# A change to a kernel

A Trainium2 kernel in raw Bass. Each change is traced through the code before it is run; then its result is given, and at the end why.

## The inputs

The reference program's inputs, by name, type and shape:

~~~text
x: float32 [4096, 128]
adj: float32 [4096, 4096]
L0_gnn_kernel: float32 [128, 128]
L0_gnn_bias: float32 [128]
L0_gnn_beta: float32 [4096]
L1_gnn_W: float32 [128, 256]
L1_gnn_b: float32 [128]
L2_gnn_W: float32 [128, 128]
L2_gnn_b: float32 [128]
L2_gnn_gamma: float32 [128]
L2_gnn_beta: float32 [128]
L3_gnn_W_self: float32 [128, 128]
L3_gnn_W_neigh: float32 [128, 128]
~~~

## The kernel

This version passes the check below. Parts that the changes do not touch are left out, as marked.

~~~python
from contextlib import ExitStack
import concourse.bass as bass
from concourse import mybir
NODES, FEATURES, LAYERS = 4096, 128, 4
P = 128
QUADRANTS, QUAD = 4, 32
CHUNK = 512
CHUNKS = NODES // CHUNK
TILE_COLUMNS = 512
TILES = NODES // TILE_COLUMNS
QUAD_COLUMNS = TILE_COLUMNS // QUADRANTS
GROUPS = CHUNK // QUAD
BLOCKS = NODES // P
PAIRS = BLOCKS // 2
TILE_PAIRS = PAIRS // TILES
ROW_BLOCKS = CHUNK // P
QUARTERED = [0, 1, 2, 4, 5, 6]
QUARTERS = len(QUARTERED)
FIRST_RING = 4
SPLIT_RING, NATIVE_RING = 6, 2
RING = SPLIT_RING + NATIVE_RING
PART_RING = 3
SPLIT = [1, 2, 3, 4, 6, 7, 8, 9, 11, 12, 13, 14]
SPLITS = len(SPLIT)
VECTOR_LOW = {3: 5, 12: 14}
GPSIMD_LOW = [n for n in SPLIT if n not in VECTOR_LOW]
NATIVE = [n for n in range(PAIRS) if n not in SPLIT]
DEGREE, CONCAT, BATCHNORM, SAGE = range(4)
OPERANDS_AFTER = {7: (0, 1), 11: (2, 3), 14: (4, 5)}
FIRST_OPERANDS = [(0, 1), (2, 3), (4, 5, 6)]
HIGH_BEFORE, HIGH_AFTER = (1, 2, 3), [(), (4,), (6, 7), (8,), (9, 11), (12,), (13,), (14,)]
TURNED_BEFORE, TURNED_AFTER = (5, 8), [(), (8,), (9,), (10, 11), (12,), (13,), (14,), (15,)]
EPS = 1e-5
SLOPE = 0.2
LOAD = 16 * QUADRANTS
LOOPS = 16 * (1 + ROW_BLOCKS)
CONSTANTS = 16 * 9
def is_number(value):
    return isinstance(value, int)
def slot_of(layer, n):
    if layer == 0:
        return n % FIRST_RING
    if n in SPLIT:
        return SPLIT.index(n) % SPLIT_RING
    return SPLIT_RING + NATIVE.index(n) % NATIVE_RING
def gnn_layers(nc, x, adj, w_degree, bias_degree, self_loop, w_concat, bias_concat, w_batch, bias_batch,
               gamma, shift_batch, w_self, w_neighbour, out):
    f32, f32r = mybir.dt.float32, mybir.dt.float32r
    ACT, ALU, AXIS = mybir.ActivationFunctionType, mybir.AluOpType, mybir.AxisListType
    ds = bass.ds
    adj_tiles = adj.rearrange("(c g r) (t q f) -> c t q r g f", g=GROUPS, r=QUAD, q=QUADRANTS, t=TILES)
    x_by_chunk = x.rearrange("(c q b j) d -> c q j b d", q=QUADRANTS, b=ROW_BLOCKS, j=QUAD)
    loops_by_block = self_loop.rearrange("(c q b j) -> b c q j", q=QUADRANTS, b=ROW_BLOCKS, j=QUAD)
    out_by_chunk = out.rearrange("(c q b j) d -> c q j b d", q=QUADRANTS, b=ROW_BLOCKS, j=QUAD)
    with ExitStack() as ctx:
        def sbuf(name, shape, dtype=f32):
            return ctx.enter_context(nc.sbuf_tensor(name, shape, dtype))
        def psum(name, shape):
            return ctx.enter_context(nc.psum_tensor(name, shape, f32))
        def sem(name):
            return ctx.enter_context(nc.semaphore(name))
        raw = sbuf("raw", [P, TILES, GROUPS, QUAD_COLUMNS])
        turned = sbuf("turned", [P, RING, 2, CHUNK])
        high = sbuf("high", [P, PART_RING, 2, CHUNK], f32r)
        low = sbuf("low", [P, PART_RING, 2, CHUNK], f32r)
        x_rows = sbuf("x_rows", [P, BLOCKS, FEATURES])
        x_blocks = sbuf("x_blocks", [P, BLOCKS, FEATURES])
        x_high = sbuf("x_high", [P, SPLITS, 2, FEATURES], f32r)
        x_low = sbuf("x_low", [P, SPLITS, 2, FEATURES], f32r)
        x_chunk = sbuf("x_chunk", [P, ROW_BLOCKS, FEATURES])
# ... lines 71 to 126 left out
        def half_of(t):
            return halves[QUARTERED.index(t) % 2 if t in QUARTERED else 2]
        def quarter_of(t):
            return quarters[QUARTERED.index(t) % 2]
# ... lines 131 to 138 left out
        pair_turned, pair_used = sem("pair_turned"), sem("pair_used")
# ... lines 140 to 158 left out
        def _(sp):
            def load(layer, c, t):
                k = CHUNKS * layer + c
                if not (is_number(k) and k == 0):
                    if layer == DEGREE or is_number(c) and c == 0 and layer == CONCAT:
                        sp.wait_ge(tile_summed, TILES * (k - 1) + t + 1)
                    else:
                        sp.wait_ge(pair_turned, PAIRS * (k - 1) + TILE_PAIRS * (t + 1))
                for q in (0, 2, 1, 3):
                    lanes = slice(QUAD * q, QUAD * (q + 1))
                    if is_number(c):
                        source = adj_tiles[c, t, q]
                    else:
                        source = adj_tiles[ds(c, 1), t, q].rearrange("a r g f -> (a r) g f")
                    sp.dma_start(raw[lanes, t, :, :], source).then_inc(tile_loaded[t], 16)
            def store(c):
                sp.wait_ge(x_normed, CHUNKS * SAGE + c + 1)
                for q in range(QUADRANTS):
                    if is_number(c):
                        target = out_by_chunk[c, q]
                    else:
                        target = out_by_chunk[ds(c, 1), q].rearrange("a j b d -> (a j) b d")
                    sp.dma_start(target, x_rows[QUAD * q:QUAD * (q + 1), ds(ROW_BLOCKS * c, ROW_BLOCKS), :],
                                 ).then_inc(stored, 16)
# ... lines 183 to 197 left out
            sp.wait_ge(stored, 16 * QUADRANTS * CHUNKS)
        @block.gpsimd
        def _(pool):
            nc.gpsimd.memset(ident[:, :], 0.0).then_inc(bits_made, 1)
            nc.gpsimd.memset(fold[:, :, :], 0.0).then_inc(bits_made, 1)
            pool.wait_ge(bits_made, 2)
            nc.gpsimd.affine_select(out=ident[:, :], in_=ident[:, :], compare_op=ALU.not_equal, fill=1.0,
                                    base=0, pattern=[[-1, P]], channel_multiplier=1).then_inc(identity_made, 1)
            pool.wait_ge(identity_made, 1)
            nc.gpsimd.memset(ones[:, :], 1.0).then_inc(ones_made, 1)
            quadrants = ident[:, :].rearrange("p (q j) -> p q j", q=QUADRANTS)
            for q in range(QUADRANTS):
                nc.gpsimd.tensor_tensor(fold[:, :, :], fold[:, :, :],
                                        quadrants[:, q:q + 1, :].to_broadcast([P, QUADRANTS, QUAD]),
                                        ALU.add).then_inc(identity_made, 1)
                pool.wait_ge(identity_made, q + 2)
            def fold_half(c, t):
                pool.wait_ge(tile_loaded[t], LOAD * (c + 1))
                if t in QUARTERED:
                    i = QUARTERED.index(t)
                    if not (is_number(c) and c == 0 and i < 2):
                        pool.wait_ge(quarter_folded, QUARTERS * c + i - 1)
                elif not (is_number(c) and c == 0 and t < TILES // 2):
                    pool.wait_ge(tile_summed, TILES * c + t - TILES // 2 + 1)
                nc.gpsimd.tensor_tensor(half_of(t), raw[:, t, :, 0:QUAD_COLUMNS // 2],
                                        raw[:, t, :, QUAD_COLUMNS // 2:QUAD_COLUMNS],
                                        ALU.add).then_inc(half_folded, 1)
            def fold_quarter(c, t):
                i = QUARTERED.index(t)
                pool.wait_ge(half_folded, TILES * c + t + 1)
                if i >= 2:
                    pool.wait_ge(tile_summed, TILES * c + QUARTERED[i - 2] + 1)
                elif not (is_number(c) and c == 0):
                    pool.wait_ge(tile_summed, TILES * (c - 1) + QUARTERED[i - 2] + 1)
                nc.gpsimd.tensor_tensor(quarter_of(t), half_of(t)[:, :, 0:QUAD_COLUMNS // 4],
                                        half_of(t)[:, :, QUAD_COLUMNS // 4:QUAD_COLUMNS // 2],
                                        ALU.add).then_inc(quarter_folded, 1)
            def fold_tile(c, t):
                fold_half(c, t)
                if t - 1 in QUARTERED:
                    fold_quarter(c, t - 1)
            def low_part(layer, c, n):
                s = SPLIT.index(n)
                pool.wait_ge(high_ready, SPLITS * (CHUNKS * (layer - 1) + c) + s + 1)
                nc.gpsimd.tensor_tensor(low[:, s % PART_RING], turned[:, slot_of(layer, n)],
                                        high[:, s % PART_RING].bitcast(f32),
                                        ALU.subtract).then_inc(low_ready, 1)
            def low_operand(layer, n):
                s = SPLIT.index(n)
                pool.wait_ge(operand_high, PAIRS * (layer - 1) + n + 1)
                nc.gpsimd.tensor_tensor(x_low[:, s], x_rows[:, 2 * n:2 * n + 2, :], x_high[:, s].bitcast(f32),
                                        ALU.subtract).then_inc(operand_low, 1)
            def add_residual(m):
                pool.wait_ge(leaky_done, m + 1)
                rows = summed[m % 3][:, :, :]
                nc.gpsimd.tensor_tensor(rows, rows, x_rows[:, ROW_BLOCKS * m:ROW_BLOCKS * (m + 1), :],
                                        ALU.add).then_inc(residual_added, 1)
            def low_operands(layer, *chunks):
                for n in SPLIT:
                    if n // TILE_PAIRS in chunks:
                        low_operand(layer, n)
            for t in range(TILES):
                fold_tile(0, t)
            with pool.Fori(1, CHUNKS - 1) as c:
# ... lines 262 to 267 left out
            pool.wait_ge(constants_loaded, CONSTANTS)
            nc.gpsimd.tensor_tensor(w3_self[:, :], w3_self[:, :], ident[:, :], ALU.add).then_inc(self_made, 1)
            for layer in range(1, LAYERS):
                if layer - 1 != BATCHNORM:
                    for n in GPSIMD_LOW:
                        low_part(layer, 0, n)
                        if n == 11:
                            low_operands(layer, CHUNKS - 1)
                else:
                    for n in HIGH_BEFORE:
                        if n in GPSIMD_LOW:
                            low_part(layer, 0, n)
                    add_residual(0)
                    add_residual(1)
                    for m in range(CHUNKS):
                        if m + 2 < CHUNKS:
                            add_residual(m + 2)
                        low_operands(layer, m)
                        for n in HIGH_AFTER[m]:
                            if n in GPSIMD_LOW:
                                low_part(layer, 0, n)
                with pool.Fori(1, CHUNKS - 1) as c:
                    for n in GPSIMD_LOW:
                        low_part(layer, c, n)
                for n in GPSIMD_LOW:
                    low_part(layer, CHUNKS - 1, n)
                    if layer < BATCHNORM and n in OPERANDS_AFTER:
                        low_operands(layer + 1, *OPERANDS_AFTER[n])
                if layer < BATCHNORM:
                    low_operands(layer + 1, CHUNKS - 2)
        @block.scalar
        def _(act):
            def lanes(q):
                return slice(QUAD * q, QUAD * (q + 1))
            act.wait_ge(tile_loaded[1], LOAD)
            for b in range(ROW_BLOCKS):
                act.dma_start(new[CHUNKS * b:CHUNKS * (b + 1), 2, :].rearrange("c (q j) -> c q j", q=QUADRANTS),
                              loops_by_block[b]).then_inc(loops_loaded, 16)
            act.dma_start(w1, w_concat).then_inc(loops_loaded, 16)
            def load_constants():
                loads = [(w0[:, :], w_degree), (w2[:, :], w_batch), (w3_self[:, :], w_self),
                         (w3_neighbour[:, :], w_neighbour),
                         (bias0[:, 0, :], bias_degree.partition_broadcast(P)),
                         (bias1[:, 0, :], bias_concat.partition_broadcast(P))]
                loads += [(to[:, :], a.rearrange("(p a) -> p a", a=1))
                          for to, a in ((bias2, bias_batch), (gamma2, gamma), (beta2, shift_batch))]
                assert CONSTANTS == 16 * len(loads)
                for to, a in loads:
                    act.dma_start(to, a).then_inc(constants_loaded, 16)
            def high_part(layer, c, n):
                s = SPLIT.index(n)
                k = CHUNKS * layer + c
                act.wait_ge(pair_turned, PAIRS * k + n + 1)
                if s >= PART_RING:
                    act.wait_ge(pair_used, PAIRS * k + SPLIT[s - PART_RING] + 1)
                elif not (is_number(k) and k == CHUNKS):
                    act.wait_ge(pair_used, PAIRS * (k - 1) + SPLIT[s - PART_RING] + 1)
                nc.scalar.activation(high[:, s % PART_RING], turned[:, slot_of(layer, n)],
                                     ACT.Copy).then_inc(high_ready, 1)
            def copy_agg(layer, c, parity):
                e = CHUNKS * layer + c
                act.wait_ge(pair_used, PAIRS * (e + 1))
                by_block = agg[:, ds(parity, 1), :].rearrange("p a (q b j) -> p (a b) q j", q=QUADRANTS, b=ROW_BLOCKS)
                if layer == BATCHNORM:
                    to = all_agg_t[:, ds(c, 1), :].rearrange("p a (b q j) -> p (a b) q j", q=QUADRANTS, b=ROW_BLOCKS)
                else:
                    to = agg_t[:, :].rearrange("p (b q j) -> p b q j", q=QUADRANTS, b=ROW_BLOCKS)
                nc.scalar.activation(to, by_block, ACT.Copy).then_inc(agg_copied, 1)
            def stage_chunk(layer, c):
                e = CHUNKS * layer + c
                if layer == DEGREE:
                    if is_number(c) and c == 0:
                        act.wait_ge(identity_made, 1)
                    else:
                        act.wait_ge(loops_added, c)
                else:
                    before = 0 if layer == CONCAT else CHUNKS
                    if is_number(c) and c == 0 and layer == CONCAT:
                        act.wait_ge(loops_added, CHUNKS)
                    else:
                        act.wait_ge(chunk_turned, before + c)
                    act.wait_ge(x_normed, e - CHUNKS + 1)
                nc.scalar.activation(x_chunk[:, :, :], x_rows[:, ds(ROW_BLOCKS * c, ROW_BLOCKS), :],
                                     ACT.Copy).then_inc(chunk_staged, 1)
                if layer == DEGREE:
                    for b in range(ROW_BLOCKS):
                        made = nc.scalar.activation(loops[:, b, :], ident[:, :], ACT.Copy,
                                                    scale=loop_rows[:, ds(ROW_BLOCKS * c + b, 1)])
                    made.then_inc(loops_made, 1)
            def copy_chunk_t(layer, c):
                n = (0 if layer == CONCAT else CHUNKS) + c
                act.wait_ge(chunk_turned, n + 1)
                act.wait_ge(y_done, CHUNKS * layer + c)
                nc.scalar.activation(x_chunk_t[:, :], x_turned[:, :], ACT.Copy).then_inc(chunk_t_copied, 1)
            def copy_degrees(c):
                act.wait_ge(degree_done, c + 1)
                for q in range(QUADRANTS):
                    done = nc.scalar.activation(row_degrees[lanes(q), :],
                                                sums[lanes(q), ROW_BLOCKS * q:ROW_BLOCKS * (q + 1)], ACT.Copy)
                done.then_inc(degree_copied, 1)
            def by_degree(layer, c):
                inverse = inv_looped if layer == DEGREE else inv_degree
                if layer == DEGREE:
                    act.wait_ge(inv_ready, c + 1)
                act.wait_ge(y_done, CHUNKS * layer + c + 1)
                for b in range(ROW_BLOCKS):
                    at = b if layer == DEGREE else ds(ROW_BLOCKS * c + b, 1)
                    scale = inverse[:, b:b + 1] if layer == DEGREE else inverse[:, at]
                    done = nc.scalar.activation(new[:, b, :], y_rows[:, b, :], ACT.Copy, scale=scale)
                done.then_inc(y_scaled, 1)
            def root(layer, c, parity=0):
                act.wait_ge(var_ready, CHUNKS * layer + c + 1)
                nc.scalar.activation(std[:, parity, :], var_eps[:, parity, :], ACT.Sqrt).then_inc(std_ready, 1)
            def normalize(layer, c, rows, parity=0):
                act.wait_ge(norm_ready, CHUNKS * layer + c + 1)
                for b in range(ROW_BLOCKS):
                    to = x_rows[:, ds(ROW_BLOCKS * c + b, 1), :].rearrange("p a d -> p (a d)")
                    done = nc.scalar.activation(to, rows[:, b, :], ACT.Identity, scale=rstd[:, parity, b:b + 1],
                                                bias=minus_mean[:, parity, b:b + 1])
                done.then_inc(x_normed, 1)
            def high_operands(layer, *chunks):
                for m in chunks:
                    act.wait_ge(x_normed, CHUNKS * (layer - 1) + m + 1)
                    act.wait_ge(pair_used, PAIRS * (CHUNKS * layer - 1) + TILE_PAIRS * (m + 1))
                    for n in range(TILE_PAIRS * m, TILE_PAIRS * (m + 1)):
                        to = x_high[:, SPLIT.index(n)] if n in SPLIT else x_blocks[:, 2 * n:2 * n + 2, :]
                        nc.scalar.activation(to, x_rows[:, 2 * n:2 * n + 2, :], ACT.Copy).then_inc(operand_high, 1)
            for m in range(CHUNKS):
# ... lines 396 to 412 left out
                stage_chunk(DEGREE, c)
                copy_degrees(c - 1)
                by_degree(DEGREE, c - 1)
                root(DEGREE, c - 1)
                normalize(DEGREE, c - 1, new)
            copy_agg(DEGREE, CHUNKS - 2, 0)
            stage_chunk(DEGREE, CHUNKS - 1)
            copy_degrees(CHUNKS - 2)
            by_degree(DEGREE, CHUNKS - 2)
            high_operands(CONCAT, *FIRST_OPERANDS[0])
            root(DEGREE, CHUNKS - 2)
            high_operands(CONCAT, *FIRST_OPERANDS[1])
            normalize(DEGREE, CHUNKS - 2, new)
            high_operands(CONCAT, *FIRST_OPERANDS[2])
            def chunk(layer, c, before):
                first = is_number(c) and c == 0
                last = is_number(c) and not first and layer < BATCHNORM
                last_c = CHUNKS - 1 if first else c - 1
                root_at, norm_at = (11, 12) if before == DEGREE else (9, 11)
                for n in SPLIT:
                    high_part(layer, c, n)
                    if n == 2:
                        copy_agg(before, last_c, 1 if first else (c + 1) % 2)
                        if layer in (CONCAT, SAGE):
                            stage_chunk(layer, c)
                    if n == 6 and before == DEGREE:
                        copy_degrees(last_c)
                    if n == 6 and before in (DEGREE, SAGE):
                        by_degree(before, last_c)
                    if n == root_at and before != BATCHNORM:
                        root(before, last_c)
                    if n == norm_at and before != BATCHNORM:
                        normalize(before, last_c, new)
                    if n == norm_at and first:
                        high_operands(layer, CHUNKS - 1)
                    if last and n in OPERANDS_AFTER:
                        high_operands(layer + 1, *OPERANDS_AFTER[n])
                if layer in (CONCAT, SAGE):
                    copy_chunk_t(layer, c)
                if last:
                    high_operands(layer + 1, CHUNKS - 2)
            for layer in (CONCAT, BATCHNORM):
                chunk(layer, 0, layer - 1)
                with act.Fori(1, CHUNKS - 1) as c:
                    chunk(layer, c, layer)
                chunk(layer, CHUNKS - 1, layer)
            high_part(SAGE, 0, HIGH_BEFORE[0])
            copy_agg(BATCHNORM, CHUNKS - 1, 1)
            for n in HIGH_BEFORE[1:]:
                high_part(SAGE, 0, n)
            act.wait_ge(bn_var_ready, 1)
            nc.scalar.activation(bn_std[:, :], bn_var_eps[:, :], ACT.Sqrt).then_inc(bn_std_ready, 1)
            def copy_h(m):
                act.wait_ge(h_done, m + 1)
                nc.scalar.activation(summed[m % 3][:, :, :], h_rows[:, m % 2], ACT.Copy).then_inc(h_copied, 1)
# ... lines 468 to 470 left out
            for m in range(CHUNKS):
# ... lines 472 to 475 left out
                if m + 3 < CHUNKS:
                    copy_h(m + 3)
                for n in HIGH_AFTER[m]:
                    high_part(SAGE, 0, n)
            stage_chunk(SAGE, 0)
            copy_chunk_t(SAGE, 0)
            with act.Fori(1, CHUNKS) as c:
                chunk(SAGE, c, SAGE)
            copy_agg(SAGE, CHUNKS - 1, 1)
            by_degree(SAGE, CHUNKS - 1)
            root(SAGE, CHUNKS - 1)
            normalize(SAGE, CHUNKS - 1, new)
        @block.vector
        def _(dve):
            def turn(layer, c, n):
                k = CHUNKS * layer + c
                t, at = n // TILE_PAIRS, 2 * QUAD * (n % TILE_PAIRS)
                if n % TILE_PAIRS == 0:
                    dve.wait_ge(tile_loaded[t], LOAD * (k + 1))
                if layer == DEGREE:
                    if not (is_number(k) and k == 0 and n < FIRST_RING):
                        dve.wait_ge(pair_used, PAIRS * k + n - FIRST_RING + 1)
                else:
                    ring, kind = (SPLIT_RING, SPLIT) if n in SPLIT else (NATIVE_RING, NATIVE)
                    i = kind.index(n)
                    if i >= ring:
                        dve.wait_ge(pair_used, PAIRS * k + kind[i - ring] + 1)
                    elif is_number(k) and k == CHUNKS:
                        if slot_of(layer, n) < FIRST_RING:
                            dve.wait_ge(pair_used, PAIRS * k - FIRST_RING + slot_of(layer, n) + 1)
                    else:
                        dve.wait_ge(pair_used, PAIRS * (k - 1) + kind[i - ring] + 1)
                nc.vector.transpose(turned[:, slot_of(layer, n)].rearrange("p b (g r) -> p g b r", g=GROUPS),
                                    raw[:, t, :, at:at + 2 * QUAD].rearrange("p g (b j) -> p g b j", b=2),
                                    ).then_inc(pair_turned, 1)
            def low_part(layer, c, n):
                s = SPLIT.index(n)
                dve.wait_ge(high_ready, SPLITS * (CHUNKS * (layer - 1) + c) + s + 1)
                nc.vector.tensor_tensor(low[:, s % PART_RING], turned[:, slot_of(layer, n)],
                                        high[:, s % PART_RING].bitcast(f32),
                                        ALU.subtract).then_inc(vector_low_ready, 1)
            def sum_tile(c, t):
                dve.wait_ge(pair_turned, PAIRS * c + TILE_PAIRS * (t + 1))
                if t in QUARTERED:
                    dve.wait_ge(quarter_folded, QUARTERS * c + QUARTERED.index(t) + 1)
                else:
                    dve.wait_ge(half_folded, TILES * c + t + 1)
                if t == 0 and not is_number(c):
                    dve.wait_ge(rows_summed, c)
                nc.vector.tensor_reduce(row_parts[:, :, t], quarter_of(t) if t in QUARTERED else half_of(t),
                                        AXIS.X, ALU.add).then_inc(tile_summed, 1)
            def sum_rows(c):
                dve.wait_ge(tile_summed, TILES * (c + 1))
                if not is_number(c):
                    dve.wait_ge(degree_done, c)
                nc.vector.tensor_reduce(row_sums[:, :], row_parts[:, :, :], AXIS.X, ALU.add).then_inc(rows_summed, 1)
            statistics_steps, refine_steps = 2, 4
            norm_steps = statistics_steps + refine_steps
# ... lines 534 to 537 left out
            def stepper(base):
                done = [0]
                def step(instruction):
                    done[0] += 1
                    instruction.then_inc(vector_step, 1)
                    dve.wait_ge(vector_step, base + done[0])
                return step, done
            def row_statistics(rows, step, parity=0):
                for b in range(ROW_BLOCKS):
                    last = nc.vector.bn_stats(stats[:, parity, b, :], rows[:, b, :])
                step(last)
            def row_variances(step, parity=0):
                nc.vector.memset(var_eps[:, parity, :], EPS)
                for b in range(ROW_BLOCKS):
                    last = nc.vector.bn_aggr(mean_var[:, parity, b, :], stats[:, parity, b, :])
                step(last)
                nc.vector.tensor_tensor(var_eps[:, parity, :], mean_var[:, parity, :, 1], var_eps[:, parity, :],
                                        ALU.add).then_inc(var_ready, 1)
            def refine(step, r, root_of, square, scratch):
                step(nc.vector.reciprocal(r, root_of))
                step(nc.vector.scalar_tensor_tensor(out=scratch, in0=r, scalar=-0.5, in1=square,
                                                    op0=ALU.mult, op1=ALU.mult))
                step(nc.vector.tensor_tensor(scratch, scratch, r, ALU.mult))
                step(nc.vector.scalar_tensor_tensor(out=r, in0=scratch, scalar=1.5, in1=r,
                                                    op0=ALU.add, op1=ALU.mult))
            def norm_factors(e, step, parity=0):
                dve.wait_ge(std_ready, e + 1)
                refine(step, rstd[:, parity, :], std[:, parity, :], var_eps[:, parity, :], newton[:, parity, :])
                nc.vector.scalar_tensor_tensor(out=minus_mean[:, parity, :], in0=mean_var[:, parity, :, 0],
                                               scalar=-1.0, in1=rstd[:, parity, :], op0=ALU.mult,
                                               op1=ALU.mult).then_inc(norm_ready, 1)
            def epilogue(layer, c):
# ... lines 570 to 572 left out
                def invert():
                    blocks = ds(ROW_BLOCKS * c, ROW_BLOCKS)
                    dve.wait_ge(degree_copied, c + 1)
                    step(nc.vector.tensor_tensor(degree[:, :], row_degrees[:, :], loop_rows[:, blocks], ALU.add))
                    nc.vector.reciprocal(inv_looped[:, :], degree[:, :]).then_inc(inv_ready, 1)
                    dve.wait_ge(inv_ready, c + 1)
                    step(nc.vector.tensor_scalar(degree[:, :], row_degrees[:, :], 1.0, None, ALU.max))
                    step(nc.vector.reciprocal(inv_degree[:, blocks], degree[:, :]))
                def combine():
                    if layer == DEGREE:
# ... lines 583 to 587 left out
                        step(nc.vector.tensor_tensor(new[:, :, :], new[:, :, :], rows, ALU.add))
                    elif layer == CONCAT:
                        dve.wait_ge(y_done, e + 1)
                        nc.vector.tensor_tensor(new[:, :, :], y_rows,
# ... lines 592 to 594 left out
                        step(nc.vector.scalar_tensor_tensor(out=new[:, :, :], in0=new[:, :, :], scalar=0.0,
                                                            in1=rows, op0=ALU.max, op1=ALU.add))
                    elif layer == BATCHNORM:
                        dve.wait_ge(y_done, e + 1)
                        nc.vector.bn_stats(bn_stats[:, ds(c, 1), :].rearrange("p a n -> p (a n)"),
# ... lines 600 to 603 left out
                def statistics():
                    if layer == SAGE:
                        dve.wait_ge(y_read, e + 1)
                    if layer != BATCHNORM:
                        row_statistics(new, step)
                def variances():
                    if layer != BATCHNORM:
                        row_variances(step)
                def factors():
                    if layer != BATCHNORM:
                        norm_factors(e, step)
                        assert done[0] == steps_of[layer], (layer, done[0])
                return (invert if layer == DEGREE else None), combine, statistics, variances, factors
            def chunk(layer, c, before, last_c):
                invert, *parts = epilogue(before, last_c) if before is not None else [None]
                at = (9, 10, 11, 12)
                for n in range(PAIRS):
                    turn(layer, c, n)
                    if before == DEGREE and n in (1, 3):
                        sum_tile(last_c, TILES - 2 + n // TILE_PAIRS)
                        if n == 3:
                            sum_rows(last_c)
                    if n == at[0] - 2 and invert:
                        invert()
                    if n in at and parts:
                        parts[at.index(n)]()
                    for pair, after in VECTOR_LOW.items():
                        if layer != DEGREE and n == after:
                            low_part(layer, c, pair)
                    if layer == DEGREE and n >= 5 and n % TILE_PAIRS == 1:
                        sum_tile(c, n // TILE_PAIRS - 2)
# ... lines 635 to 640 left out
            for layer in (CONCAT, BATCHNORM):
                chunk(layer, 0, layer - 1, CHUNKS - 1)
                with dve.Fori(1, CHUNKS) as c:
                    chunk(layer, c, layer, c - 1)
            for n in range(TURNED_BEFORE[0]):
                turn(SAGE, 0, n)
            _, combine, _, _, _ = epilogue(BATCHNORM, CHUNKS - 1)
# ... lines 648 to 654 left out
            step(nc.vector.tensor_tensor(bn_mean[:, :], bias2[:, :], bn_mean[:, :], ALU.subtract))
            turn(SAGE, 0, TURNED_BEFORE[0])
            dve.wait_ge(bn_std_ready, 1)
            refine(step, bn_rstd[:, :], bn_std[:, :], bn_var_eps[:, :], bn_newton[:, :])
# ... lines 659 to 662 left out
            step(nc.vector.tensor_tensor(bn_shift[:, :], bn_shift[:, :], beta2[:, :], ALU.add))
            nc.vector.tensor_scalar(shift_diag, ident[:, :], bn_shift[:, 0:1], None, ALU.mult,
                                    ).then_inc(shift_ready, 1)
            dve.wait_ge(scale_spread, 1)
            nc.vector.tensor_tensor(w2_scaled, sums[:, 0:FEATURES], w2[:, :], ALU.mult).then_inc(weights_scaled, 1)
            def leaky(m):
                dve.wait_ge(h_copied, m + 1)
                rows = summed[m % 3][:, :, :]
                nc.vector.scalar_tensor_tensor(out=rows, in0=h_rows[:, m % 2], scalar=SLOPE, in1=rows,
                                               op0=ALU.mult, op1=ALU.max).then_inc(leaky_done, 1)
            def chunk_statistics(m):
                dve.wait_ge(residual_added, m + 1)
                row_statistics(summed[m % 3], step, m % 2)
                row_variances(step, m % 2)
            for n in range(TURNED_BEFORE[0] + 1, TURNED_BEFORE[1]):
                turn(SAGE, 0, n)
            leaky(0)
            leaky(1)
            low_part(SAGE, 0, 3)
            chunk_statistics(0)
            for m in range(CHUNKS):
                norm_factors(CHUNKS * BATCHNORM + m, step, m % 2)
                if m + 2 < CHUNKS:
                    leaky(m + 2)
                if m + 1 < CHUNKS:
                    chunk_statistics(m + 1)
                for n in TURNED_AFTER[m]:
                    turn(SAGE, 0, n)
            low_part(SAGE, 0, 12)
            assert first_step[BATCHNORM] + done[0] == first_step[SAGE], done[0]
            with dve.Fori(1, CHUNKS) as c:
                chunk(SAGE, c, SAGE, c - 1)
            for part in epilogue(SAGE, CHUNKS - 1)[1:]:
                part()
        @block.tensor
        def _(pe):
            def multiply(layer, c, n):
                k = CHUNKS * layer + c
                first = is_number(c) and c == 0
                into = agg[:, 0, :] if first else agg[:, ds(c % 2, 1), :].rearrange("p a n -> p (a n)")
                if layer == DEGREE or n not in SPLIT:
                    operands = x_blocks
                    if first and layer == DEGREE:
                        operands = x_rows
                        if n % TILE_PAIRS == 0:
                            pe.wait_ge(rows_loaded[n // TILE_PAIRS], LOAD)
                    elif first and layer > DEGREE:
                        pe.wait_ge(operand_high, PAIRS * (layer - 1) + n + 1)
                    pe.wait_ge(pair_turned, PAIRS * k + n + 1)
                    for b in range(2):
                        last = nc.tensor.matmul(into, operands[:, 2 * n + b, :], turned[:, slot_of(layer, n), b, :],
                                                start=n == 0 and b == 0, stop=n == PAIRS - 1 and b == 1)
                else:
                    s = SPLIT.index(n)
                    if first:
                        pe.wait_ge(operand_low, SPLITS * (layer - 1) + s + 1)
                    pe.wait_ge(high_ready, SPLITS * (k - CHUNKS) + s + 1)
                    for b in range(2):
                        for part in (x_high[:, s], x_low[:, s]):
                            nc.tensor.matmul(into, part[:, b, :], high[:, s % PART_RING, b, :],
                                             start=False, stop=False)
                    if n in GPSIMD_LOW:
                        pe.wait_ge(low_ready, len(GPSIMD_LOW) * (k - CHUNKS) + GPSIMD_LOW.index(n) + 1)
                    else:
                        pe.wait_ge(vector_low_ready, len(VECTOR_LOW) * (k - CHUNKS) + list(VECTOR_LOW).index(n) + 1)
                    for b in range(2):
                        last = nc.tensor.matmul(into, x_high[:, s, b, :], low[:, s % PART_RING, b, :],
                                                start=False, stop=False)
                last.then_inc(pair_used, 1)
            def place_loops():
                pe.wait_ge(loops_loaded, LOOPS)
                pe.wait_ge(identity_made, 1)
                nc.tensor.transpose(sums[:, 0:BLOCKS], loops_raw,
                                    ident[0:BLOCKS, 0:BLOCKS]).then_inc(loops_placed, 1)
            def own_rows(layer, c):
                if layer == DEGREE:
                    into = agg[:, ds(c % 2, 1), :].rearrange("p a (q b j) -> p (a b) q j", q=QUADRANTS, b=ROW_BLOCKS)
                    if is_number(c) and c == 0:
                        pe.wait_ge(identity_made, 1 + QUADRANTS)
                        pe.wait_ge(ones_made, 1)
                        for a in range(2):
                            last = nc.tensor.transpose(x_turned[:, FEATURES * a:FEATURES * (a + 1)],
                                                       w1[:, FEATURES * a:FEATURES * (a + 1)], ident[:, :])
                        last.then_inc(w1_turned, 1)
                    pe.wait_ge(loops_made, c + 1)
                    for b in range(ROW_BLOCKS):
                        last = nc.tensor.matmul(into[:, b], x_chunk[:, b, :],
                                                loops[:, b, :].rearrange("p (q j) -> p q j", q=QUADRANTS),
                                                start=False, stop=False)
                    last.then_inc(loops_added, 1)
                elif layer != BATCHNORM:
                    pe.wait_ge(chunk_staged, CHUNKS * (1 if layer == CONCAT else 2) + c + 1)
                    before = (0 if layer == CONCAT else CHUNKS) + c
                    if not (is_number(before) and before == 0):
                        pe.wait_ge(chunk_t_copied, before)
                    else:
                        pe.wait_ge(w1_copied, 1)
                    for b in range(ROW_BLOCKS):
                        last = nc.tensor.transpose(x_turned[:, P * b:P * (b + 1)], x_chunk[:, b, :], ident[:, :])
                    last.then_inc(chunk_turned, 1)
            def weights(layer, c):
                e = CHUNKS * layer + c
                if layer == DEGREE:
                    pe.wait_ge(rows_summed, c + 1)
                    nc.tensor.matmul(sums[:, 0:GROUPS], fold[:, :, :].rearrange("p u j -> p (u j)"), row_sums[:, :],
                                     start=True, stop=True).then_inc(degree_done, 1)
                pe.wait_ge(agg_copied, e + 1)
                if is_number(e) and e > 0 and c == CHUNKS - 1 and layer == SAGE:
                    pe.wait_ge(y_read, e)
                if layer in (CONCAT, SAGE):
                    pe.wait_ge(chunk_t_copied, (0 if layer == CONCAT else CHUNKS) + c + 1)
                if layer == BATCHNORM:
                    last = nc.tensor.matmul(y[:, :], w2[:, :], all_agg_t[:, ds(c, 1), :].rearrange("p a n -> p (a n)"),
                                            start=True, stop=True)
                for b in range(ROW_BLOCKS if layer != BATCHNORM else 0):
                    cols = slice(P * b, P * (b + 1))
                    if layer == DEGREE:
                        last = nc.tensor.matmul(y[:, cols], agg_t[:, cols], w0[:, :], start=True, stop=True)
                    elif layer == CONCAT:
                        nc.tensor.matmul(y[:, cols], x_chunk_t[:, cols], w1_t[:, 0, :], start=True, stop=False)
                        last = nc.tensor.matmul(y[:, cols], agg_t[:, cols], w1_t[:, 1, :], start=False, stop=True)
                    else:
                        nc.tensor.matmul(y_self[:, cols], x_chunk_t[:, cols], w3_self[:, :], start=True, stop=True)
                        last = nc.tensor.matmul(y[:, cols], agg_t[:, cols], w3_neighbour[:, :], start=True, stop=True)
                last.then_inc(y_done, 1)
            def chunk(layer, c, before, last_c):
                for n in range(PAIRS):
                    multiply(layer, c, n)
                    if is_number(c) and c == 0 and layer == DEGREE and n == 7:
                        place_loops()
                    if before is not None and n == (3 if before == DEGREE else 1):
                        weights(before, last_c)
                    if n == 12:
                        own_rows(layer, c)
            def batch_normed(m):
                if m >= 2:
                    pe.wait_ge(leaky_done, m - 1)
                for b in range(ROW_BLOCKS):
                    cols = slice(P * b, P * (b + 1))
                    nc.tensor.matmul(h[:, m % 2, cols], ones[:, :], shift_diag, start=True, stop=False)
                    last = nc.tensor.matmul(h[:, m % 2, cols], all_agg_t[:, m, cols], w2_scaled,
                                            start=False, stop=True)
                last.then_inc(h_done, 1)
            for layer in (DEGREE, CONCAT, BATCHNORM):
                chunk(layer, 0, layer - 1 if layer else None, CHUNKS - 1)
# ... lines 808 to 829 left out
_INS = ["x", "adj", "L0_gnn_kernel", "L0_gnn_bias", "L0_gnn_beta", "L1_gnn_W", "L1_gnn_b", "L2_gnn_W", "L2_gnn_b",
        "L2_gnn_gamma", "L2_gnn_beta", "L3_gnn_W_self", "L3_gnn_W_neigh"]
def kernel(**inputs):
# ... lines 833 to 837 left out
    for name in _INS:
        a = np.ascontiguousarray(inputs[name])
        arrays[f"in_{name}"] = a
        args.append(nc.dram_tensor(f"in_{name}", a.shape, mybir.dt.from_np(a.dtype), kind="ExternalInput").ap())
    args.append(nc.dram_tensor("out", (NODES, FEATURES), mybir.dt.float32, kind="ExternalOutput").ap())
# ... lines 843 to 845 left out
~~~

## The check

Each version is built for the chip and then run in the instruction-level simulator with its race detector on. The run must end, and the outputs must be finite and agree with the reference within bounds. A version can fail by a data race, a semaphore race, a deadlock, NaN or inf, wrong values, a read of memory that it has not written, or a refusal by the build. The simulator fills memory that was never written with NaN and refuses most reads of bytes that still belong to an earlier tile.

## Change 1, to the kernel above

~~~diff
--- before.py
+++ after.py
@@ -17,19 +17,21 @@
 QUARTERED = [0, 1, 2, 4, 5, 6]
 QUARTERS = len(QUARTERED)
 FIRST_RING = 4
-SPLIT_RING, NATIVE_RING = 6, 2
+SPLIT_RING, NATIVE_RING = 5, 3
 RING = SPLIT_RING + NATIVE_RING
-PART_RING = 3
-SPLIT = [1, 2, 3, 4, 6, 7, 8, 9, 11, 12, 13, 14]
+SPLIT = [1, 2, 4, 5, 7, 8, 10, 11, 13, 14, 15]
 SPLITS = len(SPLIT)
-VECTOR_LOW = {3: 5, 12: 14}
+SPLIT_SLOTS = [0, 1, 2, 3, 4, 0, 1, 2, 3, 4, 2]
+NATIVE_SLOTS = [0, 1, 2, 0, 1]
+PART_RING, PART_SLOTS = 3, [0, 1, 2, 0, 1, 2, 0, 1, 2, 0, 1]
+VECTOR_LOW = {14: 15}
 GPSIMD_LOW = [n for n in SPLIT if n not in VECTOR_LOW]
 NATIVE = [n for n in range(PAIRS) if n not in SPLIT]
 DEGREE, CONCAT, BATCHNORM, SAGE = range(4)
 OPERANDS_AFTER = {7: (0, 1), 11: (2, 3), 14: (4, 5)}
 FIRST_OPERANDS = [(0, 1), (2, 3), (4, 5, 6)]
-HIGH_BEFORE, HIGH_AFTER = (1, 2, 3), [(), (4,), (6, 7), (8,), (9, 11), (12,), (13,), (14,)]
-TURNED_BEFORE, TURNED_AFTER = (5, 8), [(), (8,), (9,), (10, 11), (12,), (13,), (14,), (15,)]
+HIGH_BEFORE, HIGH_AFTER = (1, 2, 4), [(), (5,), (7,), (8, 10), (11,), (13,), (14,), (15,)]
+TURNED_BEFORE, TURNED_AFTER = (6, 8), [(), (8,), (9,), (10,), (11, 12), (13,), (14,), (15,)]
 EPS = 1e-5
 SLOPE = 0.2
 LOAD = 16 * QUADRANTS
@@ -37,12 +39,17 @@
 CONSTANTS = 16 * 9
 def is_number(value):
     return isinstance(value, int)
+def held_before(slots, i):
+    earlier = [j for j in range(i) if slots[j] == slots[i]]
+    if earlier:
+        return earlier[-1], 0
+    return max(j for j in range(len(slots)) if slots[j] == slots[i]), 1
 def slot_of(layer, n):
     if layer == 0:
         return n % FIRST_RING
     if n in SPLIT:
-        return SPLIT.index(n) % SPLIT_RING
-    return SPLIT_RING + NATIVE.index(n) % NATIVE_RING
+        return SPLIT_SLOTS[SPLIT.index(n)]
+    return SPLIT_RING + NATIVE_SLOTS[NATIVE.index(n)]
 def gnn_layers(nc, x, adj, w_degree, bias_degree, self_loop, w_concat, bias_concat, w_batch, bias_batch,
                gamma, shift_batch, w_self, w_neighbour, out):
     f32, f32r = mybir.dt.float32, mybir.dt.float32r
@@ -239,8 +246,8 @@
             def low_part(layer, c, n):
                 s = SPLIT.index(n)
                 pool.wait_ge(high_ready, SPLITS * (CHUNKS * (layer - 1) + c) + s + 1)
-                nc.gpsimd.tensor_tensor(low[:, s % PART_RING], turned[:, slot_of(layer, n)],
-                                        high[:, s % PART_RING].bitcast(f32),
+                nc.gpsimd.tensor_tensor(low[:, PART_SLOTS[s]], turned[:, slot_of(layer, n)],
+                                        high[:, PART_SLOTS[s]].bitcast(f32),
                                         ALU.subtract).then_inc(low_ready, 1)
             def low_operand(layer, n):
                 s = SPLIT.index(n)
@@ -318,11 +325,10 @@
                 s = SPLIT.index(n)
                 k = CHUNKS * layer + c
                 act.wait_ge(pair_turned, PAIRS * k + n + 1)
-                if s >= PART_RING:
-                    act.wait_ge(pair_used, PAIRS * k + SPLIT[s - PART_RING] + 1)
-                elif not (is_number(k) and k == CHUNKS):
-                    act.wait_ge(pair_used, PAIRS * (k - 1) + SPLIT[s - PART_RING] + 1)
-                nc.scalar.activation(high[:, s % PART_RING], turned[:, slot_of(layer, n)],
+                before, ago = held_before(PART_SLOTS, s)
+                if not (ago and is_number(k) and k == CHUNKS):
+                    act.wait_ge(pair_used, PAIRS * (k - ago) + SPLIT[before] + 1)
+                nc.scalar.activation(high[:, PART_SLOTS[s]], turned[:, slot_of(layer, n)],
                                      ACT.Copy).then_inc(high_ready, 1)
             def copy_agg(layer, c, parity):
                 e = CHUNKS * layer + c
@@ -428,16 +434,16 @@
                 first = is_number(c) and c == 0
                 last = is_number(c) and not first and layer < BATCHNORM
                 last_c = CHUNKS - 1 if first else c - 1
-                root_at, norm_at = (11, 12) if before == DEGREE else (9, 11)
+                root_at, norm_at = (10, 11) if before == DEGREE else (8, 10)
                 for n in SPLIT:
                     high_part(layer, c, n)
                     if n == 2:
                         copy_agg(before, last_c, 1 if first else (c + 1) % 2)
                         if layer in (CONCAT, SAGE):
                             stage_chunk(layer, c)
-                    if n == 6 and before == DEGREE:
+                    if n == 5 and before == DEGREE:
                         copy_degrees(last_c)
-                    if n == 6 and before in (DEGREE, SAGE):
+                    if n == 5 and before in (DEGREE, SAGE):
                         by_degree(before, last_c)
                     if n == root_at and before != BATCHNORM:
                         root(before, last_c)
@@ -496,23 +502,21 @@
                     if not (is_number(k) and k == 0 and n < FIRST_RING):
                         dve.wait_ge(pair_used, PAIRS * k + n - FIRST_RING + 1)
                 else:
-                    ring, kind = (SPLIT_RING, SPLIT) if n in SPLIT else (NATIVE_RING, NATIVE)
-                    i = kind.index(n)
-                    if i >= ring:
-                        dve.wait_ge(pair_used, PAIRS * k + kind[i - ring] + 1)
-                    elif is_number(k) and k == CHUNKS:
+                    slots, kind = (SPLIT_SLOTS, SPLIT) if n in SPLIT else (NATIVE_SLOTS, NATIVE)
+                    before, ago = held_before(slots, kind.index(n))
+                    if ago and is_number(k) and k == CHUNKS:
                         if slot_of(layer, n) < FIRST_RING:
                             dve.wait_ge(pair_used, PAIRS * k - FIRST_RING + slot_of(layer, n) + 1)
                     else:
-                        dve.wait_ge(pair_used, PAIRS * (k - 1) + kind[i - ring] + 1)
+                        dve.wait_ge(pair_used, PAIRS * (k - ago) + kind[before] + 1)
                 nc.vector.transpose(turned[:, slot_of(layer, n)].rearrange("p b (g r) -> p g b r", g=GROUPS),
                                     raw[:, t, :, at:at + 2 * QUAD].rearrange("p g (b j) -> p g b j", b=2),
                                     ).then_inc(pair_turned, 1)
             def low_part(layer, c, n):
                 s = SPLIT.index(n)
                 dve.wait_ge(high_ready, SPLITS * (CHUNKS * (layer - 1) + c) + s + 1)
-                nc.vector.tensor_tensor(low[:, s % PART_RING], turned[:, slot_of(layer, n)],
-                                        high[:, s % PART_RING].bitcast(f32),
+                nc.vector.tensor_tensor(low[:, PART_SLOTS[s]], turned[:, slot_of(layer, n)],
+                                        high[:, PART_SLOTS[s]].bitcast(f32),
                                         ALU.subtract).then_inc(vector_low_ready, 1)
             def sum_tile(c, t):
                 dve.wait_ge(pair_turned, PAIRS * c + TILE_PAIRS * (t + 1))
@@ -678,7 +682,6 @@
                 turn(SAGE, 0, n)
             leaky(0)
             leaky(1)
-            low_part(SAGE, 0, 3)
             chunk_statistics(0)
             for m in range(CHUNKS):
                 norm_factors(CHUNKS * BATCHNORM + m, step, m % 2)
@@ -688,7 +691,8 @@
                     chunk_statistics(m + 1)
                 for n in TURNED_AFTER[m]:
                     turn(SAGE, 0, n)
-            low_part(SAGE, 0, 12)
+            for n in VECTOR_LOW:
+                low_part(SAGE, 0, n)
             assert first_step[BATCHNORM] + done[0] == first_step[SAGE], done[0]
             with dve.Fori(1, CHUNKS) as c:
                 chunk(SAGE, c, SAGE, c - 1)
@@ -719,15 +723,15 @@
                     pe.wait_ge(high_ready, SPLITS * (k - CHUNKS) + s + 1)
                     for b in range(2):
                         for part in (x_high[:, s], x_low[:, s]):
-                            nc.tensor.matmul(into, part[:, b, :], high[:, s % PART_RING, b, :],
+                            nc.tensor.matmul(into, part[:, b, :], high[:, PART_SLOTS[s], b, :],
                                              start=False, stop=False)
                     if n in GPSIMD_LOW:
                         pe.wait_ge(low_ready, len(GPSIMD_LOW) * (k - CHUNKS) + GPSIMD_LOW.index(n) + 1)
                     else:
                         pe.wait_ge(vector_low_ready, len(VECTOR_LOW) * (k - CHUNKS) + list(VECTOR_LOW).index(n) + 1)
                     for b in range(2):
-                        last = nc.tensor.matmul(into, x_high[:, s, b, :], low[:, s % PART_RING, b, :],
-                                                start=False, stop=False)
+                        last = nc.tensor.matmul(into, x_high[:, s, b, :], low[:, PART_SLOTS[s], b, :],
+                                                start=False, stop=n == PAIRS - 1 and b == 1)
                 last.then_inc(pair_used, 1)
             def place_loops():
                 pe.wait_ge(loops_loaded, LOOPS)
~~~

### Trace

1. The diff, in order.
 - Constants: `SPLIT` becomes 11 pairs, so `NATIVE` = [0,3,6,9,12]. `turned` still has RING = 8 slots, divided 5+3. `SPLIT_SLOTS`, `NATIVE_SLOTS` and `PART_SLOTS` replace the modulo indexing. `VECTOR_LOW` = {14: 15}, so `GPSIMD_LOW` = [1,2,4,5,7,8,10,11,13,15].
 - SAGE schedules: `HIGH_*` and `TURNED_*` are renumbered.
 - `held_before`/`slot_of`: compute the previous holder of a slot.
 - Pool `low_part`: indexes `high`, `low`.
 - ACT `high_part`: new waits on `pair_used`. ACT `chunk`: root, normalize and degree positions move.
 - DVE `turn`: new waits. DVE `low_part`: new index. SAGE tail: `low_part(SAGE, 0, 3)` removed, and a loop over `VECTOR_LOW` at the end.
 - PE `multiply`: new index, and `stop` on n = 15 in the split branch.

2. Shapes and space. `x_high` and `x_low` are dimensioned by `SPLITS`, now 11, so they shrink. `high` and `low` keep `PART_RING` = 3, and the largest `PART_SLOTS` value is 2. `turned` indices run 0..4 for split and 5..7 for native. No access leaves its tensor.

3. Is a `turned` slot rewritten too early? Pair 15 (index 10) takes slot 2; `held_before` gives index 7, n = 11, same chunk. Pair 4 in the next chunk gets index 10, n = 15, ago 1. Native 9 waits for 0, 12 for 3, and the next chunk's 6 for its own previous use. In the first CONCAT chunk (k = 8), slots 0..3 wait for 128 - 4 + slot + 1, the last DEGREE holder n = 12 + slot. Slots 4..7 have no DEGREE holder, since `n % FIRST_RING` stays below 4. For a split pair, `pair_used` comes from the last matmul, which PE issues only after `high_ready` and the low semaphore, so the ACT, Pool and DVE readers of `turned` are covered as well.

4. Are `high` and `low` slots safe with two producers of `low`? Part slot 1 goes to s = 1, 4, 7, 10; s = 1 of the next chunk waits for n = 15 of the last one. s = 9 (n = 14, low written by DVE, slot 0) follows s = 6 (n = 10): ACT waits `pair_used` for 10, then raises `high_ready`, and DVE waits on that before writing `low`. s = 0 of the next chunk waits for n = 14. Ordered through semaphores on both sides.

5. PSUM flags. n = 0 is native and keeps `start=n == 0 and b == 0`. The final split matmul at n = 15 now carries `stop`. The Trainium skill's PSUM page says `last_mm` has no observable effect on hardware, and the group is opened once, so the accumulation remains one group.

6. Can the moved ACT epilogue deadlock? For a non-DEGREE predecessor, `root` follows `high_part(8)`, which needs `pair_used` of 4. `var_ready` comes from DVE after `turn(11)`, which also needs only pair 4. `normalize` follows `high_part(10)`, needing pair 5; `norm_ready` comes after `turn(12)`, needing pair 3. For DEGREE, `copy_degrees` after high 5 waits for PE's `weights` after n = 3, and DVE's `invert` after `turn(7)` waits for that copy. By the printed waits this ends.
 At the chunk's end: `turn(15)` needs pair 11, then DVE makes low 14, which needs high 14, needing pair 10. High 15 needs pair 11 and turn 15. No cycle here.

7. `GPSIMD_LOW` no longer holds 14. Which other code iterates it? Pool's last-chunk loop reads `for n in GPSIMD_LOW:` / `low_part(layer, CHUNKS - 1, n)` / `if layer < BATCHNORM and n in OPERANDS_AFTER:` / `low_operands(layer + 1, *OPERANDS_AFTER[n])`. `OPERANDS_AFTER` = {7: (0,1), 11: (2,3), 14: (4,5)}. Keys 7 and 11 are in the new `GPSIMD_LOW`; 14 is not. Before, `VECTOR_LOW` had 3 and 12, so 14 was reached. ACT's counterpart iterates `SPLIT`, which still has 14, so `high_operands(layer + 1, 4, 5)` does run. The condition holds for layer 1, which prepares BATCHNORM's operands.
 So Pool skips `low_operands(2, 4, 5)`: pairs 8, 10 and 11, s = 5, 6, 7.

8. Count `operand_low`. The CONCAT preparation is partly left out (lines 262 to 267); PE's CONCAT waits run to `SPLITS * 0 + 10 + 1` = 11, and the full set of 11 low operands gives 11. For BATCHNORM, Pool adds: chunks 0,1 → pairs 1,2 → 13; chunks 2,3 → pairs 4,5,7 → 16; chunks 4,5 skipped; `low_operands(2, CHUNKS - 2)` → pair 13 → 17. Then in BATCHNORM chunk 0, after `low_part(11)`, `low_operands(layer, CHUNKS - 1)` → pairs 14,15 → 19. No more before layer 3.

9. PE in BATCHNORM chunk 0 waits `operand_low` >= 11 + s + 1. Pair 8 (s = 5) needs 17: met by pair 13's increment, while `x_low[:, 5]` still holds CONCAT's remainder. Pair 10 needs 18 and pair 11 needs 19: met by pairs 14 and 15. Can those two arrive? Pool's `low_part(11)` needs high 11, which needs pair 7; ACT's `high_operands(2, 7)` comes after high 10. Yes. Pair 13 (s = 8) needs 20. The value is 19.

10. Could anything raise it to 20? Only Pool's `low_operand` increments it. Its next call is in the layer 3 block, after all BATCHNORM `low_part` calls. In chunk 1 `low_part(2, c, 1)` needs ACT's high 1, which waits for `pair_used` of n = 14 in chunk 0. PE has not passed n = 13. Pool waits on ACT, ACT on PE, PE on Pool: a closed cycle. If the CONCAT preparation had instead given fewer than 11, PE would have stopped sooner.

11. Is a race met earlier? The stale reads of `x_low` for s = 5, 6, 7 have no concurrent writer, and `operand_low` has one in-order producer. Their wrong values never reach an output, as the run does not end.

12. SAGE's renumbered schedules: `HIGH_BEFORE` plus `HIGH_AFTER` cover all 11 pairs, and the turned lists cover 6..15 after the initial six. They are not reached.

13. Weighing: the slot tables hold, but the missing `low_operands(2, 4, 5)` leaves `operand_low` at 19 against a wait for 20, on every schedule. The forecast is a deadlock in the first BATCHNORM chunk, at PE's pair 13.

Verdict before the run: it deadlocks (chance of passing: 2 in 100).

### Result

The version deadlocked.

~~~text
DeadlockException: Deadlock detected!
simulate(): machine quiescent with 8 timeline(s) still parked — deadlock:
  Core 0: PE waits for PL, PL waits for ACT, ACT waits for PE.
  The program has branches, so an instruction said to be still to come may never run.
  Core 0: PE is stuck at I-4527 (EventSemaphore, just before kernel.py:726): operand_low (Sem152) is 19 and must be >= 20. PL I-1655 (TensorTensor, kernel.py:255) would add 1, but comes 37 instructions after I-1583, where PL is stuck; 10 more instructions would add to it.
  Core 0: PL is stuck at I-1583 (TensorTensor, kernel.py:249): high_ready (Sem128) is 99 and must be >= 100. ACT I-2323 (Activation, kernel.py:331) would add 1, but ACT is stuck at it; 43 more instructions would add to it.
  Core 0: ACT is stuck at I-2323 (Activation, kernel.py:331): pair_used (Sem127) is 269 and must be >= 271. PE I-4534 (Matmult, kernel.py:733) would add 1, but comes 6 instructions after I-4527, where PE is stuck; 50 more instructions would add to it.
  Core 0: SP is stuck at I-5249 (FusedRegOps, just before kernel.py:180): pair_turned (Sem126) is 276 and must be >= 278. DVE I-3364 (StreamTranspose, kernel.py:512) adds 1 on each pass of its loop, and DVE is stuck in that loop at I-3382; 47 more instructions would add to it.
  Core 0: DVE is stuck at I-3382 (StreamTranspose, kernel.py:512): pair_used (Sem127) is 269 and must be >= 272. PE I-4534 (Matmult, kernel.py:733) would add 1, bu
~~~

## Trying a fix

Steps 7 to 10 found it: PE at `operand_low` 19 against 20, PL at `high_ready` 99 against 100, ACT at `pair_used` 269 against 271. One repair is to make Pool visit key 14 as ACT does, without giving Pool the low part that DVE makes.

~~~diff
--- before.py
+++ after.py
@@ -297,6 +297,7 @@
                     for n in GPSIMD_LOW:
                         low_part(layer, c, n)
-                for n in GPSIMD_LOW:
-                    low_part(layer, CHUNKS - 1, n)
+                for n in SPLIT:
+                    if n in GPSIMD_LOW:
+                        low_part(layer, CHUNKS - 1, n)
                     if layer < BATCHNORM and n in OPERANDS_AFTER:
                         low_operands(layer + 1, *OPERANDS_AFTER[n])
~~~

Pool now makes operands 8, 10 and 11 before low part 15, in ACT's order, so `operand_low` can reach 22. ACT's `high_operands` for chunks 4 and 5 needs pairs only through 11, which PE can finish first, so the added waits should close no cycle. SAGE's renumbered schedules run for the first time; their printed waits look consistent, but PE's interleaving with `batch_normed` and part of ACT's loop are left out, and that is the remaining risk. Chance of passing: 87 in 100.

The patched version passed the check.

The run confirms that the repaired Pool loop ends the deadlock and that the SAGE schedules run through; on a chip the patched version was not run. It does not prove the left-out lines on a chip. The patch cures the fault: Pool performs the skipped work, and DVE keeps low part 14. It gives up no part of the change. Another way to mend it would be to replace the key 14 of `OPERANDS_AFTER` by a pair that both loops visit, such as 13, which is in both `SPLIT` and `GPSIMD_LOW`.

## Why change 1 failed

The rule comes from the code: `OPERANDS_AFTER` takes effect on Pool only for keys that its last-chunk loop visits, so each key has to be in the list which that loop walks. Before the change `VECTOR_LOW` held 3 and 12, which left all three keys on Pool.

A chip would be harmed too: no engine can raise these semaphores, and the Trainium skill's page on debugging hangs lists an unsatisfiable set of semaphore waits as a cause (not run).

The trace in hindsight. The forecast of a deadlock was right. Step 7 decided it, by asking which other loops iterate `GPSIMD_LOW`; steps 8 to 10 hold as well.

Step 8 took 11 for CONCAT although part of that preparation is left out; the printed value of `operand_low` bears it out. Step 6 rested on printed waits, with `combine` partly left out. The failing run got past the CONCAT chunks and into BATCHNORM chunk 0, and the patched version ran to the end. Step 12's SAGE schedules were not reached in the failing run; the patched version keeps those lists unchanged and passes with them.

To carry over. When a change moves an item from one engine's work list to another's, check every table keyed by that item whose entries fire only inside a loop over the old list, and recount the semaphore those entries feed.
